# A change to a kernel

A Trainium2 kernel in Tile for eight cores. Each change is traced through the code before it is run; then its result is given, and at the end why.

## The inputs

From the reference program:

~~~python
kernel_name = 'mk_adaln_d1_jaxref_r8_edb1f9'
~~~

The reference program's inputs, by name, type and shape, before any split over the cores:

~~~text
L0_attn_x: bfloat16 [1, 2048, 256]
L0_attn_A_log: bfloat16 [256, 16]
L0_attn_D_param: bfloat16 [256]
L0_attn_x_proj_w: bfloat16 [160, 256]
L0_attn_dt_proj_w: bfloat16 [256, 128]
L0_attn_dt_proj_b: bfloat16 [256]
L0_ffn_gate_w: bfloat16 [704, 256]
L0_ffn_up_w: bfloat16 [704, 256]
L0_ffn_down_w: bfloat16 [256, 704]
L0_ffn_gate_s: bfloat16 [704]
L0_ffn_up_s: bfloat16 [704]
L0_ffn_down_s: bfloat16 [256]
L0_c: bfloat16 [1, 256]
L0_wmod: bfloat16 [256, 1536]
~~~

## The kernel

This version passes the check below.

~~~python
import numpy as np
import concourse.bass as bass
import concourse.tile as tile
from concourse import mybir
DT = mybir.dt
ALU = mybir.AluOpType
AF = mybir.ActivationFunctionType
AX = mybir.AxisListType
F32, BF = DT.float32, DT.bfloat16
NI = 704
IT = [(i * 128, 128) for i in range(5)] + [(640, 64)]
ALL = [list(range(8))]
def input_shard_spec():
    return {"L0_attn_x": (None, ("core_a", "core_b", "hbm"), None)}
def kernel(tc, ins, outs):
    nc = tc.nc
    V, S, P, T, Y = nc.vector, nc.scalar, nc.gpsimd, nc.tensor, nc.sync
    out = outs[0]
    x = ins["L0_attn_x"][0]
    mask_tab = nc.inline_tensor(np.tril(np.ones((8, 8), np.float32), -1), name="mask_tab")
    pid = nc.sync.partition_id()
    with tc.sbuf_pool(name="sb", bufs=1) as sb, tc.psum_pool(name="ps", bufs=1) as ps, \
            tc.tile_pool(name="dr", bufs=1, space=bass.MemoryType.DRAM) as dr:
        def t(shape, dt, name):
            return sb.tile(shape, dt, name=name)
        everyS = t([128, 8, 2], F32, "everyS")
        everyH = [t([128, 8, 16], F32, "everyH%d" % h) for h in range(2)]
        full = [t([128, 8, 256], BF, "full%d" % j) for j in range(2)]
        shared = [everyS[:], everyH[0][:], everyH[1][:], full[0][:], full[1][:]]
        eng = mybir.EngineType
        with tc.manual_schedule(engines={eng.PE, eng.DVE, eng.Activation, eng.Pool, eng.SP}):
            xt = t([128, 2, 256], BF, "xt")
            wmod = t([128, 2, 1536], BF, "wmod")
            ccol = t([128, 2], BF, "ccol")
            dtw = t([128, 2, 128], BF, "dtw")
            xpw = t([128, 256], BF, "xpw")
            bcw = t([32, 256], BF, "bcw")
            alog = t([128, 2, 16], BF, "alog")
            dtb = t([1, 256], BF, "dtb")
            dpar = t([128, 2], BF, "dpar")
            mask = t([128, 8], F32, "mask")
            sc = t([128, 2, 6], BF, "sc")
            dns = t([128, 2], BF, "dns")
            wn = {nm: t([128, 6, 256], BF, nm + "w") for nm in ("gate", "up")}
            dwn = t([128, 2, NI], BF, "dwn")
            ident = t([128, 128], BF, "ident")
            zeros = t([128, 512], BF, "zeros")
            ones = t([1, 256], BF, "ones")
            mhalf = t([128, 2], F32, "mhalf")
            dumi = t([1, 1], F32, "dumi")
            dumo = t([1, 8], F32, "dumo")
            apr = [t([128, 16, 128], F32, "apr%d" % h) for h in range(2)]
            hs = [t([128, 16, 128], BF, "hs%d" % h) for h in range(2)]
            E = [t([128, 16, 130], BF, "E%d" % h) for h in range(2)]
            wa = [t([128, 16, 128], BF, "wa%d" % h) for h in range(2)]
            qq = [t([128, 16, 128], BF, "qq%d" % h) for h in range(2)]
            ae = [t([128, 16, 128], BF, "ae%d" % h) for h in range(2)]
            G = [t([128, 16, 128], BF, "G%d" % h) for h in range(2)]
            ch = [[t([128, 16, 128], BF, "ch%d%d" % (h, j)) for j in range(2)] for h in range(2)]
            ec = [[t([128, 16, 128], BF, "ec%d%d" % (h, j)) for j in range(2)] for h in range(2)]
            sendH = [t([128, 16], F32, "sendH%d" % h) for h in range(2)]
            hc = [t([128, 16], F32, "hc%d" % h) for h in range(2)]
            hw = [t([128, 16, 8], F32, "hw%d" % h) for h in range(2)]
            dH = [t([128, 16, 128], BF, "dH%d" % h) for h in range(2)]
            W = t([128, 2, 16, 8], F32, "W")
            gT = {nm: t([128, 2, 768], BF, nm + "T") for nm in ("gate", "up")}
            py = [ps.tile([128, 256], F32, name="py%d" % j, tag="py%d" % j, bufs=1) for j in range(2)]
            def pa():
                return ps.tile([128, 512], F32, name="pa", tag="pa", bufs=3)
            def pb():
                return ps.tile([128, 512], F32, name="pb", tag="pb", bufs=2)
            def pm():
                return ps.tile([128, 512], F32, name="pm", tag="pm", bufs=1)
            def fl(ap):
                return ap.rearrange("p a b -> p (a b)")
            def diag(out_ap, col, n):
                P.affine_select(out=out_ap, in_=col.unsqueeze(2).to_broadcast([128, n, 128]), compare_op=ALU.is_equal,
                                fill=0.0, base=0, pattern=[[0, n], [-1, 128]], channel_multiplier=1)
            V.memset(sc[:], 0.0)
            wmv = ins["L0_wmod"].rearrange("(k p) n -> p k n", p=128)
            Y.dma_start(out=xt[:], in_=x.rearrange("(p two) d -> p two d", two=2))
            S.dma_start(out=dtw[:], in_=ins["L0_attn_dt_proj_w"].rearrange("(k p) r -> p k r", p=128))
            P.dma_start(out=alog[:], in_=ins["L0_attn_A_log"].rearrange("(k p) n -> p k n", p=128))
            Y.dma_start(out=ccol[:], in_=ins["L0_c"].rearrange("o (k p) -> p (o k)", p=128))
            Y.dma_start(out=xpw[:], in_=ins["L0_attn_x_proj_w"][0:128, :])
            Y.dma_start(out=wmod[:, :, 0:512], in_=wmv[:, :, 0:512])
            Y.dma_start(out=bcw[:], in_=ins["L0_attn_x_proj_w"][128:160, :])
            Y.dma_start(out=dtb[:], in_=ins["L0_attn_dt_proj_b"][:].unsqueeze(0))
            Y.dma_start(out=wmod[:, :, 512:1536], in_=wmv[:, :, 512:1536])
            Y.dma_start(out=dpar[:], in_=ins["L0_attn_D_param"].rearrange("(k p) -> p k", p=128))
            Y.dma_start(out=dns[:], in_=ins["L0_ffn_down_s"].rearrange("(k p) -> p k", p=128))
            for j, nm in enumerate(("gate_s", "up_s")):
                s_ = ins["L0_ffn_" + nm]
                Y.dma_start(out=sc[:, j, 0:5], in_=s_[0:640].rearrange("(a p) -> p a", p=128))
                Y.dma_start(out=sc[0:64, j, 5:6], in_=s_[640:704].rearrange("(p o) -> p o", o=1))
            Y.dma_start(out=mask[:], in_=mask_tab[bass.ds(pid, 1), :].to_broadcast([128, 8]))
            V.memset(ident[:], 0.0)
            V.memset(zeros[:], 0.0)
            V.memset(mhalf[:], -0.5)
            V.memset(dumi[:], 0.0)
            V.memset(ones[:], 1.0)
            S.activation(out=dumo[:, 0:1], in_=dumi[:], func=AF.Exp)
            P.affine_select(out=ident[:], in_=ident[:], compare_op=ALU.not_equal, fill=1.0, base=0,
                            pattern=[[-1, 128]], channel_multiplier=1)
            for h in range(2):
                P.memset(apr[h][:, :, 0:1], 0.0)
                P.memset(E[h][:, :, 0:1], 1.0)
                P.memset(ch[h][0][:, :, 0:1], 0.0)
            for nm in ("gate", "up"):
                P.memset(gT[nm][:, :, 704:768], 0.0)
            def warm(k):
                for _ in range(k):
                    p = pm()
                    T.matmul(p[:], zeros[:, 0:128], zeros[:], start=True, stop=True)
            for j in range(2):
                T.matmul(py[j][:], zeros[:, 0:128], zeros[:, 0:256], start=True, stop=False, skip_group_check=True)
            warm(3)
            st = t([128, 2, 6], F32, "st")
            mv = t([128, 2, 2], F32, "mv")
            ve = t([128, 2], F32, "ve")
            rs = t([128, 2], F32, "rs")
            xn = t([128, 2, 256], BF, "xn")
            sg = t([128, 2], F32, "sg")
            cs = t([128, 2], BF, "cs")
            mod = t([128, 6, 2], F32, "mod")
            Aexp = t([128, 2, 16], F32, "Aexp")
            An = t([128, 2, 16], BF, "An")
            dA = [t([128, 16, 128], BF, "dA%d" % h) for h in range(2)]
            def modul(lo, hi, c):
                p = pm()
                for m in range(lo, hi):
                    for h in range(2):
                        for k in range(2):
                            c0 = m * 256 + h * 128
                            T.matmul(p[:, m * 2 + h:m * 2 + h + 1], wmod[:, k, c0:c0 + 128], cs[:, k:k + 1],
                                     start=(k == 0), stop=(k == 1))
                V.tensor_copy(out=mod[:, lo:hi, :].rearrange("p a b -> p (a b)"), in_=p[:, lo * 2:hi * 2])
                V.tensor_scalar(out=mod[:, c, :], in0=mod[:, c, :], scalar1=1.0, scalar2=None, op0=ALU.add)
            for j in range(2):
                V.bn_stats(out=st[:, j, :], in_=xt[:, j, :])
            for j in range(2):
                V.bn_aggr(out=mv[:, j, :], in_=st[:, j, :])
            V.tensor_scalar(out=ve[:], in0=mv[:, :, 1], scalar1=1e-5, scalar2=None, op0=ALU.add)
            P.tensor_tensor(out=rs[:], in0=ve[:], in1=mhalf[:], op=ALU.pow)
            S.activation(out=sg[:], in_=ccol[:], func=AF.Exp, scale=-1.0)
            V.tensor_scalar(out=sg[:], in0=sg[:], scalar1=1.0, scalar2=None, op0=ALU.add)
            V.reciprocal(out=sg[:], in_=sg[:])
            V.tensor_tensor(out=cs[:], in0=sg[:], in1=ccol[:], op=ALU.mult)
            for j in range(2):
                V.tensor_scalar(out=xn[:, j, :], in0=xt[:, j, :], scalar1=mv[:, j, 0:1], scalar2=rs[:, j:j + 1],
                                op0=ALU.subtract, op1=ALU.mult)
            dtwT = t([128, 256], BF, "dtwT")
            pw = ps.tile([128, 2, 128], BF, name="pw", tag="pb", bufs=2)
            for k in range(2):
                T.transpose(pw[:, k, :], dtw[:, k, :], ident[:])
            S.copy(out=dtwT[:], in_=fl(pw[:]))
            warm(1)
            S.activation(out=Aexp[:], in_=alog[:], func=AF.Exp)
            V.tensor_scalar(out=An[:], in0=Aexp[:], scalar1=-1.0, scalar2=None, op0=ALU.mult)
            diag(dA[0][:], An[:, 0, :], 16)
            w2 = t([128, 2, 256], BF, "w2")
            pq = pb()
            for k in range(2):
                T.matmul(pq[:, k * 256:(k + 1) * 256], xpw[:, k * 128:(k + 1) * 128], dtwT[:], start=True, stop=True)
            S.copy(out=fl(w2[:]), in_=pq[:])
            S.activation(out=dumo[:, 1:2], in_=Aexp[0:1, 0, 0:1], func=AF.Softplus)
            warm(1)
            modul(0, 2, 1)
            wbc = t([128, 2, 32], BF, "wbc")
            pw2 = ps.tile([128, 2, 32], BF, name="pw2", tag="pb", bufs=2)
            for k in range(2):
                T.transpose(pw2[:, k, :], bcw[:, k * 128:(k + 1) * 128], ident[0:32, 0:32])
            px = ps.tile([128, 2, 256], BF, name="px", tag="pa", bufs=3)
            for j in range(2):
                for h in range(2):
                    T.transpose(px[:, h, j * 128:(j + 1) * 128], xn[:, j, h * 128:(h + 1) * 128], ident[:])
            pd = pb()
            for h in range(2):
                T.matmul(pd[:, h * 256:(h + 1) * 256], dtb[:, h * 128:(h + 1) * 128], ones[:], start=(h == 0), stop=False, skip_group_check=True)
            warm(1)
            hT = t([128, 2, 256], BF, "hT")
            V.tensor_scalar(out=hT[:, 0, :], in0=px[:, 0, :], scalar1=mod[:, 1, 0:1], scalar2=mod[:, 0, 0:1],
                            op0=ALU.mult, op1=ALU.add)
            V.tensor_scalar(out=hT[:, 1, :], in0=px[:, 1, :], scalar1=mod[:, 1, 1:2], scalar2=mod[:, 0, 1:2],
                            op0=ALU.mult, op1=ALU.add)
            V.tensor_copy(out=wbc[:], in_=pw2[:])
            pbt = pm()
            for j in range(2):
                for k in range(2):
                    T.matmul(pbt[:, j * 32:(j + 1) * 32], hT[:, k, j * 128:(j + 1) * 128], wbc[:, k, :],
                             start=(k == 0), stop=(k == 1))
            bct = t([128, 2, 32], BF, "bct")
            V.tensor_copy(out=fl(bct[:]), in_=pbt[:, 0:64])
            for k in range(2):
                for h in range(2):
                    T.matmul(pd[:, h * 256:(h + 1) * 256], w2[:, k, h * 128:(h + 1) * 128], hT[:, k, :], start=False, stop=(k == 1), skip_group_check=True)
            dl = t([128, 2, 256], BF, "dl")
            S.activation(out=fl(dl[:]), in_=pd[:], func=AF.Softplus)
            S.activation(out=dumo[:, 2:3], in_=dl[0:1, 0, 0:1], func=AF.Exp)
            pcc = pb()
            for k in range(2):
                T.matmul(pcc[0:16, 0:256], wbc[:, k, 16:32], hT[:, k, :], start=(k == 0), stop=(k == 1))
            cc16 = t([16, 256], BF, "cc16")
            M = [t([128, 16, 128], BF, "M%d" % j) for j in range(2)]
            for q in range(2):
                for j in (1, 0):
                    diag(M[j][:, q * 8:q * 8 + 8, :], bct[:, j, q * 8:q * 8 + 8], 8)
            dx = t([128, 2, 256], BF, "dx")
            dxt = t([128, 2, 256], BF, "dxt")
            dsum = t([128, 2, 128], BF, "dsum")
            Sb = t([128, 2, 128], BF, "Sb")
            sendS = t([128, 2], F32, "sendS")
            cbm = t([128, 16], F32, "cbm")
            cb = t([128, 1], F32, "cb")
            dcb = t([128, 128], BF, "dcb")
            dD = t([128, 2, 128], BF, "dD")
            gt = t([128, 2, 2], F32, "gt")
            gm = t([128, 2, 2], F32, "gm")
            dsf = t([128, 2], F32, "dsf")
            ddn = t([128, 2, 128], BF, "ddn")
            z = t([128, 2, 128], BF, "z")
            dga = t([128, 2, 128], BF, "dga")
            mga = t([128, 2, 8], F32, "mga")
            dpg = t([128, 2], F32, "dpg")
            dsc = t([128, 2, 6, 128], BF, "dsc")
            Sm = t([128, 2, 8], F32, "Sm")
            Sp = t([128, 2, 8], F32, "Sp")
            with tc.collective(replica_groups=ALL, shared_outs=shared, sems=5) as cc:
                def bcast(i, dst, srcap, acq):
                    cc.remote_dma_broadcast_einops(dst, srcap, remote_sem=cc.sems[i], repeat="R p f -> S p R f")
                    cc.wait_inc(cc.sems[i], 16, acquire=[acq])
                def A1(g):
                    h, ns = g // 4, slice((g % 4) * 4, (g % 4) * 4 + 4)
                    pe = pa()
                    T.matmul(pe[:], dl[:, h, 128:256], fl(dA[h][:, ns, :]), start=True, stop=True)
                    S.activation(out=fl(wa[h][:, ns, :]), in_=pe[:], func=AF.Exp)
                def A2(g):
                    h, ns = g // 4, slice((g % 4) * 4, (g % 4) * 4 + 4)
                    pe = pa()
                    for n in range(4):
                        T.matmul(pe[:, n * 128:(n + 1) * 128], dA[h][:, (g % 4) * 4 + n, :], dsum[:, h, :], start=True, stop=True)
                    S.activation(out=apr[h][:, ns, 1:128], in_=pe[:].rearrange("p (n k) -> p n k", n=4)[:, :, 1:128], func=AF.Exp)
                def Q(g):
                    h, ns = g // 4, slice((g % 4) * 4, (g % 4) * 4 + 4)
                    V.tensor_tensor(out=qq[h][:, ns, :], in0=wa[h][:, ns, :],
                                    in1=dxt[:, 0:1, h * 128:(h + 1) * 128].to_broadcast([128, 4, 128]), op=ALU.mult)
                pps = {}
                def PP(g):
                    h, ns = g // 4, slice((g % 4) * 4, (g % 4) * 4 + 4)
                    pp = pps[g] = pb()
                    T.matmul(pp[:], dxt[:, 1, h * 128:(h + 1) * 128], fl(M[1][:, ns, :]), start=True, stop=False, skip_group_check=True)
                    for n in range(4):
                        m = (g % 4) * 4 + n
                        T.matmul(pp[:, n * 128:(n + 1) * 128], qq[h][:, m, :], M[0][:, m, :], start=False, stop=(n == 3), skip_group_check=True)
                def SC(g):
                    h, ns = g // 4, slice((g % 4) * 4, (g % 4) * 4 + 4)
                    V.tensor_tensor_scan(out=fl(hs[h][:, ns, :]), data0=fl(apr[h][:, ns, :]), data1=pps[g][:],
                                         initial=0.0, op0=ALU.mult, op1=ALU.add)
                def P2(g):
                    h, ns = g // 4, slice((g % 4) * 4, (g % 4) * 4 + 4)
                    pe = pa()
                    for n in range(4):
                        T.matmul(pe[:, n * 128:(n + 1) * 128], dA[h][:, (g % 4) * 4 + n, :], dl[:, h, 0:128], start=True, stop=True)
                    S.activation(out=fl(ae[h][:, ns, :]), in_=pe[:], func=AF.Exp)
                    pe = pa()
                    for n in range(4):
                        T.matmul(pe[:, n * 128:(n + 1) * 128], dA[h][:, (g % 4) * 4 + n, :], Sb[:, h, :], start=True, stop=True)
                    S.activation(out=E[h][:, ns, 1:129], in_=pe[:].rearrange("p (n k) -> p n k", n=4), func=AF.Exp)
                def mul(e, o, a, b, n0, n1):
                    e.tensor_tensor(out=o[:, n0:n1, :], in0=a[:, n0:n1, :], in1=b[:, n0:n1, :], op=ALU.mult)
                CR = t([128, 16, 256], BF, "CR")
                Co, Ce = CR[:, :, 128:256], CR[:, :, 0:128]
                def mG(e, h, n0, n1):
                    mul(e, G[h], ae[h], Ce, n0, n1)
                def mEC(e, h, j, n0, n1):
                    if j:
                        mul(e, ec[h][1], E[h][:, :, 1:129], Co, n0, n1)
                    else:
                        mul(e, ec[h][0], E[h][:, :, 0:128], G[h], n0, n1)
                def mCH(e, h, j, n0, n1):
                    if j:
                        mul(e, ch[h][1], hs[h], Co, n0, n1)
                    else:
                        mul(e, ch[h][0][:, :, 1:128], hs[h][:, :, 0:127], G[h][:, :, 1:128], n0, n1)
                def carry(h):
                    V.tensor_tensor(out=hw[h][:], in0=W[:, h], in1=everyH[h][:].rearrange("p j n -> p n j"), op=ALU.mult)
                    V.tensor_reduce(out=hc[h][:], in_=hw[h][:], op=ALU.add, axis=AX.X)
                V.tensor_tensor(out=dx[:], in0=dl[:], in1=hT[:], op=ALU.mult)
                V.tensor_tensor(out=dsum[:], in0=dl[:, :, 0:128], in1=dl[:, :, 128:256], op=ALU.add)
                V.tensor_copy(out=cc16[:], in_=pcc[0:16, 0:256])
                for nm in ("gate", "up"):
                    Y.dma_start(out=wn[nm][:, 0:5, :], in_=ins["L0_ffn_%s_w" % nm][0:640, :].rearrange("(a p) d -> p a d", p=128))
                cdr = dr.tile([16, 256], BF, name="cdr")
                Y.dma_start(out=cdr[:], in_=cc16[:])
                Y.dma_start(out=CR[:], in_=cdr[:].unsqueeze(0).to_broadcast([128, 16, 256]))
                for nm in ("gate", "up"):
                    Y.dma_start(out=wn[nm][0:64, 5, :], in_=ins["L0_ffn_%s_w" % nm][640:704, :])
                Y.dma_start(out=dwn[:], in_=ins["L0_ffn_down_w"].rearrange("(k p) i -> p k i", p=128))
                A1(0)
                pdx = ps.tile([128, 2, 256], BF, name="pdx", tag="pm", bufs=1)
                for j in range(2):
                    for h in range(2):
                        T.transpose(pdx[:, j, h * 128:(h + 1) * 128], dx[:, h, j * 128:(j + 1) * 128], ident[:])
                V.tensor_copy(out=dxt[:], in_=pdx[:])
                A2(0)
                A1(1)
                A2(1)
                Q(0)
                V.tensor_tensor(out=cbm[:], in0=bct[:, 0, 0:16], in1=bct[:, 0, 16:32], op=ALU.mult)
                Q(1)
                V.tensor_reduce(out=cb[:], in_=cbm[:], op=ALU.add, axis=AX.X)
                A1(2)
                PP(0)
                SC(0)
                A2(2)
                PP(1)
                for h in range(2):
                    V.tensor_tensor_scan(out=Sb[:, h, :], data0=dsum[:, h, :], data1=zeros[:, 0:128], initial=0.0, op0=ALU.add, op1=ALU.add)
                V.tensor_copy(out=sendS[:], in_=Sb[:, :, 127])
                diag(dA[1][:], An[:, 1, :], 16)
                bcast(0, everyS[:], sendS[:], everyS[:])
                diag(dsc[:].rearrange("p a b c -> p (a b) c"), fl(sc[:]), 12)
                Q(2)
                SC(1)
                A1(3)
                A2(3)
                PP(2)
                modul(2, 6, 4)
                P2(0)
                Q(3)
                SC(2)
                V.tensor_scalar(out=gt[:], in0=mod[:].rearrange("p (a three) h -> p a three h", three=3)[:, :, 2, :], scalar1=0.0, scalar2=2.0,
                                op0=ALU.is_ge, op1=ALU.mult)
                V.scalar_tensor_tensor(out=gm[:], in0=mod[:].rearrange("p (a three) h -> p a three h", three=3)[:, :, 2, :], scalar=-1.0, in1=mod[:].rearrange("p (a three) h -> p a three h", three=3)[:, :, 2, :], op0=ALU.mult, op1=ALU.max)
                V.tensor_scalar(out=gm[:], in0=gm[:], scalar1=0.25, scalar2=None, op0=ALU.max)
                V.scalar_tensor_tensor(out=gt[:], in0=gt[:], scalar=-1.0, in1=gm[:], op0=ALU.add, op1=ALU.mult)
                PP(3)
                P2(1)
                A1(4)
                A2(4)
                V.tensor_tensor(out=dsf[:], in0=gt[:, 1, :], in1=dns[:], op=ALU.mult)
                V.tensor_tensor(out=dpg[:], in0=gt[:, 0, :], in1=dpar[:], op=ALU.mult)
                V.tensor_scalar(out=dcb[:], in0=ident[:], scalar1=cb[:], scalar2=None, op0=ALU.mult)
                V.tensor_tensor(out=Sm[:], in0=everyS[:].rearrange("p j h -> p h j"), in1=mask[:].unsqueeze(1).to_broadcast([128, 2, 8]), op=ALU.mult)
                for h in range(2):
                    V.tensor_scalar(out=mga[:, h, :], in0=mask[:], scalar1=gt[:, 0, h:h + 1], scalar2=None, op0=ALU.mult)
                    V.tensor_tensor_scan(out=Sp[:, h, :], data0=Sm[:, h, :], data1=zeros[:, 0:8], initial=0.0, op0=ALU.add, op1=ALU.add)
                SC(3)
                for h in range(2):
                    V.tensor_scalar(out=Sp[:, h, :], in0=Sp[:, h, :], scalar1=-1.0, scalar2=Sp[:, h, 7:8], op0=ALU.mult, op1=ALU.add)
                V.tensor_copy(out=sendH[0][:], in_=hs[0][:, :, 127])
                mG(P, 0, 0, 4)
                mG(P, 0, 4, 8)
                for h in range(2):
                    P.tensor_tensor(out=W[:, h], in0=An[:, h, :].unsqueeze(2).to_broadcast([128, 16, 8]),
                                    in1=Sp[:, h, :].unsqueeze(1).to_broadcast([128, 16, 8]), op=ALU.mult)
                bcast(1, everyH[0][:], sendH[0][:], everyH[0][:])
                P2(2)
                Q(4)
                PP(4)
                A1(5)
                A2(5)
                SC(4)
                mG(P, 0, 8, 12)
                diag(dga[:], gt[:, 0, :], 2)
                diag(dD[:], dpg[:], 2)
                diag(ddn[:], dsf[:], 2)
                P2(3)
                Q(5)
                PP(5)
                A1(6)
                A2(6)
                S.activation(out=W[:], in_=W[:], func=AF.Exp)
                for h in range(2):
                    P.tensor_tensor(out=W[:, h], in0=W[:, h], in1=mga[:, h:h + 1, :].to_broadcast([128, 16, 8]), op=ALU.mult)
                mG(P, 0, 12, 16)
                mEC(P, 0, 1, 0, 8)
                SC(5)
                pz = pm()
                for h in range(2):
                    T.matmul(pz[:, h * 128:(h + 1) * 128], dxt[:, 0, h * 128:(h + 1) * 128], dcb[:], start=True, stop=True)
                S.copy(out=fl(z[:]), in_=pz[:, 0:256])
                A1(7)
                Q(6)
                PP(6)
                A2(7)
                SC(6)
                P2(4)
                P2(5)
                Q(7)
                PP(7)
                carry(0)
                for j in range(2):
                    for h in range(2):
                        T.matmul(py[j][:, h * 128:(h + 1) * 128], hT[:, h, j * 128:(j + 1) * 128], dD[:, h, :], start=False, stop=False, skip_group_check=True)
                for h in range(2):
                    T.matmul(py[0][:, h * 128:(h + 1) * 128], z[:, h, :], dga[:, h, :], start=False, stop=False, skip_group_check=True)
                for j in range(2):
                    T.matmul(py[j][:], ident[:], xt[:, j, :], start=False, stop=False, skip_group_check=True)
                P2(6)
                P2(7)
                SC(7)
                V.tensor_copy(out=sendH[1][:], in_=hs[1][:, :, 127])
                bcast(2, everyH[1][:], sendH[1][:], everyH[1][:])
                diag(dH[0][:], hc[0][:], 16)
                mEC(P, 0, 1, 8, 16)
                def gprep(w_, nm, k):
                    for a, b in ((0, 4), (4, 6)):
                        pt = pa()
                        for it in range(a, b):
                            i0, isz = IT[it]
                            T.matmul(pt[:, i0 - a * 128:i0 - a * 128 + isz], wn[nm][0:isz, it, k * 128:(k + 1) * 128],
                                     dsc[0:isz, w_, it, 0:isz], start=True, stop=True)
                        e0 = min(b * 128, NI)
                        S.copy(out=gT[nm][:, k, a * 128:e0], in_=pt[:, 0:e0 - a * 128])
                dwT = t([128, 6, 256], BF, "dwT")
                def dprep(a):
                    pt = pa()
                    for it in range(a, a + 2):
                        i0, isz = IT[it]
                        for k in range(2):
                            c0 = (it - a) * 256 + k * 128
                            T.matmul(pt[0:isz, c0:c0 + 128], dwn[:, k, i0:i0 + isz], ddn[:, k, :], start=True, stop=True)
                    if a < 4:
                        S.copy(out=fl(dwT[:, a:a + 2, :]), in_=pt[:])
                    else:
                        S.copy(out=dwT[:, 4, :], in_=pt[:, 0:256])
                        S.copy(out=dwT[0:64, 5, :], in_=pt[0:64, 256:512])
                def ysum(h, j, a, rhs, last=False):
                    for n in range(16):
                        T.matmul(py[j][:, h * 128:(h + 1) * 128], a[:, n, :], rhs[:, h, :] if rhs is dga else rhs[:, n, :], start=False,
                                 stop=(last and n == 15), skip_group_check=True)
                mCH(V, 1, 1, 0, 16)
                gprep(0, "gate", 0)
                mCH(V, 0, 1, 0, 16)
                ysum(1, 1, ch[1][1], dga)
                gprep(0, "gate", 1)
                mEC(V, 1, 1, 0, 16)
                ysum(0, 1, ch[0][1], dga)
                gprep(1, "up", 0)
                mCH(V, 0, 0, 0, 16)
                ysum(0, 1, ec[0][1], dH[0])
                carry(1)
                diag(dH[1][:, 8:16, :], hc[1][:, 8:16], 8)
                for n in range(8):
                    if n < 4:
                        V.tensor_scalar(out=dH[1][:, n, :], in0=ident[:], scalar1=hc[1][:, n:n + 1], scalar2=None, op0=ALU.mult)
                    else:
                        S.activation(out=dH[1][:, n, :], in_=ident[:], func=AF.Copy, scale=hc[1][:, n:n + 1])
                mG(P, 1, 0, 4)
                mG(P, 1, 4, 8)
                ysum(1, 1, ec[1][1], dH[1], True)
                gprep(1, "up", 1)
                dprep(0)
                dprep(2)
                dprep(4)
                S.activation(out=dumo[:, 3:4], in_=E[1][0:1, 15, 100:101], func=AF.Silu)
                ysum(0, 0, ch[0][0], dga)
                x1 = t([128, 2, 256], F32, "x1")
                st2 = t([128, 2, 6], F32, "st2")
                mv2 = t([128, 2, 2], F32, "mv2")
                rs2 = t([128, 2], F32, "rs2")
                xn2 = t([128, 2, 256], BF, "xn2")
                h2 = [[t([128, 128], BF, "h2%d%d" % (j, h)) for h in range(2)] for j in range(2)]
                sil = t([128, 2, 6, 128], BF, "sil")
                hd = t([128, 2, 6, 128], BF, "hd")
                res = t([128, 2, 256], BF, "res")
                ov = out[0].rearrange("(r p two) d -> p r two d", r=8, two=2)
                def x1stat(j):
                    V.bn_stats(out=st2[:, j, :], in_=py[j][:])
                    V.bn_aggr(out=mv2[:, j, :], in_=st2[:, j, :])
                    V.tensor_scalar(out=rs2[:, j:j + 1], in0=mv2[:, j, 1:2], scalar1=1e-5, scalar2=None, op0=ALU.add)
                    P.tensor_tensor(out=rs2[:, j:j + 1], in0=rs2[:, j:j + 1], in1=mhalf[:, 0:1], op=ALU.pow)
                    S.copy(out=x1[:, j, :], in_=py[j][:])
                def xnorm(j):
                    V.tensor_scalar(out=xn2[:, j, :], in0=py[j][:], scalar1=mv2[:, j, 0:1], scalar2=rs2[:, j:j + 1],
                                    op0=ALU.subtract, op1=ALU.mult)
                    pt = ps.tile([128, 2, 128], BF, name="pt", tag="pb", bufs=2)
                    for h in range(2):
                        T.transpose(pt[:, h, :], xn2[:, j, h * 128:(h + 1) * 128], ident[:])
                    V.tensor_scalar(out=h2[j][0][:], in0=pt[:, 0, :], scalar1=mod[:, 4, 0:1], scalar2=mod[:, 3, 0:1],
                                    op0=ALU.mult, op1=ALU.add)
                    V.tensor_scalar(out=h2[j][1][:], in0=pt[:, 1, :], scalar1=mod[:, 4, 1:2], scalar2=mod[:, 3, 1:2],
                                    op0=ALU.mult, op1=ALU.add)
                pgs = {}
                def GU(j, a):
                    pg = pgs[j, a] = pa()
                    for g_, nm in enumerate(("gate", "up")):
                        for it in range(a, a + 2):
                            c0 = (g_ * 2 + it - a) * 128
                            for k in range(2):
                                T.matmul(pg[:, c0:c0 + 128], gT[nm][:, k, it * 128:(it + 1) * 128], h2[j][k][:], start=(k == 0), stop=(k == 1))
                    S.activation(out=fl(sil[:, j, a:a + 2, :]), in_=pg[:, 0:256], func=AF.Silu)
                def HD(j, a):
                    V.tensor_tensor(out=fl(hd[:, j, a:a + 2, :]), in0=fl(sil[:, j, a:a + 2, :]), in1=pgs[j, a][:, 256:512], op=ALU.mult)
                pos = {}
                def DN(j, a, b):
                    if a == 0:
                        pos[j] = pb()
                    for it in range(a, b):
                        isz = IT[it][1]
                        T.matmul(pos[j][:, 0:256], hd[0:isz, j, it, :], dwT[0:isz, it, :], start=(it == 0), stop=(it == 5))
                def FIN(j):
                    V.tensor_tensor(out=res[:, j, :], in0=pos[j][:, 0:256], in1=x1[:, j, :], op=ALU.add)
                    bcast(4 - j, full[j][:], res[:, j, :], full[j][:])
                    Y.dma_start(out=ov[:, :, j, :], in_=full[j][:])
                mEC(V, 0, 0, 0, 16)
                x1stat(1)
                mG(V, 1, 8, 16)
                ysum(0, 0, ec[0][0], dH[0])
                warm(2)
                xnorm(1)
                mCH(V, 1, 0, 0, 16)
                GU(1, 0)
                GU(1, 2)
                GU(1, 4)
                HD(1, 0)
                HD(1, 2)
                HD(1, 4)
                ysum(1, 0, ch[1][0], dga)
                mEC(V, 1, 0, 0, 16)
                DN(1, 0, 6)
                ysum(1, 0, ec[1][0], dH[1], True)
                x1stat(0)
                FIN(1)
                warm(3)
                xnorm(0)
                GU(0, 0)
                GU(0, 2)
                GU(0, 4)
                HD(0, 0)
                HD(0, 2)
                DN(0, 0, 4)
                HD(0, 4)
                DN(0, 4, 6)
                FIN(0)
~~~

## The check

Each version is built for the chip and then run in the instruction-level simulator with its race detector on. The run must end, and the outputs must be finite and agree with the reference within bounds. A version can fail by a data race, a semaphore race, a deadlock, NaN or inf, wrong values, a read of memory that it has not written, or a refusal by the build. The simulator fills memory that was never written with NaN and refuses most reads of bytes that still belong to an earlier tile. Tile gives a tile its slot at its first write; tiles of one tag take their slots in the order in which the code first writes them, while other ready work may be reordered; a deadlock over slots is found when the kernel is built.

## Change 1, to the kernel above

~~~diff
--- before.py
+++ after.py
@@ -134,6 +134,8 @@
                             c0 = m * 256 + h * 128
                             T.matmul(p[:, m * 2 + h:m * 2 + h + 1], wmod[:, k, c0:c0 + 128], cs[:, k:k + 1],
                                      start=(k == 0), stop=(k == 1))
+                return p
+            def modev(p, lo, hi, c):
                 V.tensor_copy(out=mod[:, lo:hi, :].rearrange("p a b -> p (a b)"), in_=p[:, lo * 2:hi * 2])
                 V.tensor_scalar(out=mod[:, c, :], in0=mod[:, c, :], scalar1=1.0, scalar2=None, op0=ALU.add)
             for j in range(2):
@@ -164,47 +166,11 @@
                 T.matmul(pq[:, k * 256:(k + 1) * 256], xpw[:, k * 128:(k + 1) * 128], dtwT[:], start=True, stop=True)
             S.copy(out=fl(w2[:]), in_=pq[:])
             S.activation(out=dumo[:, 1:2], in_=Aexp[0:1, 0, 0:1], func=AF.Softplus)
-            warm(1)
-            modul(0, 2, 1)
+            modev(modul(0, 2, 1), 0, 2, 1)
             wbc = t([128, 2, 32], BF, "wbc")
             pw2 = ps.tile([128, 2, 32], BF, name="pw2", tag="pb", bufs=2)
             for k in range(2):
                 T.transpose(pw2[:, k, :], bcw[:, k * 128:(k + 1) * 128], ident[0:32, 0:32])
-            px = ps.tile([128, 2, 256], BF, name="px", tag="pa", bufs=3)
-            for j in range(2):
-                for h in range(2):
-                    T.transpose(px[:, h, j * 128:(j + 1) * 128], xn[:, j, h * 128:(h + 1) * 128], ident[:])
-            pd = pb()
-            for h in range(2):
-                T.matmul(pd[:, h * 256:(h + 1) * 256], dtb[:, h * 128:(h + 1) * 128], ones[:], start=(h == 0), stop=False, skip_group_check=True)
-            warm(1)
-            hT = t([128, 2, 256], BF, "hT")
-            V.tensor_scalar(out=hT[:, 0, :], in0=px[:, 0, :], scalar1=mod[:, 1, 0:1], scalar2=mod[:, 0, 0:1],
-                            op0=ALU.mult, op1=ALU.add)
-            V.tensor_scalar(out=hT[:, 1, :], in0=px[:, 1, :], scalar1=mod[:, 1, 1:2], scalar2=mod[:, 0, 1:2],
-                            op0=ALU.mult, op1=ALU.add)
-            V.tensor_copy(out=wbc[:], in_=pw2[:])
-            pbt = pm()
-            for j in range(2):
-                for k in range(2):
-                    T.matmul(pbt[:, j * 32:(j + 1) * 32], hT[:, k, j * 128:(j + 1) * 128], wbc[:, k, :],
-                             start=(k == 0), stop=(k == 1))
-            bct = t([128, 2, 32], BF, "bct")
-            V.tensor_copy(out=fl(bct[:]), in_=pbt[:, 0:64])
-            for k in range(2):
-                for h in range(2):
-                    T.matmul(pd[:, h * 256:(h + 1) * 256], w2[:, k, h * 128:(h + 1) * 128], hT[:, k, :], start=False, stop=(k == 1), skip_group_check=True)
-            dl = t([128, 2, 256], BF, "dl")
-            S.activation(out=fl(dl[:]), in_=pd[:], func=AF.Softplus)
-            S.activation(out=dumo[:, 2:3], in_=dl[0:1, 0, 0:1], func=AF.Exp)
-            pcc = pb()
-            for k in range(2):
-                T.matmul(pcc[0:16, 0:256], wbc[:, k, 16:32], hT[:, k, :], start=(k == 0), stop=(k == 1))
-            cc16 = t([16, 256], BF, "cc16")
-            M = [t([128, 16, 128], BF, "M%d" % j) for j in range(2)]
-            for q in range(2):
-                for j in (1, 0):
-                    diag(M[j][:, q * 8:q * 8 + 8, :], bct[:, j, q * 8:q * 8 + 8], 8)
             dx = t([128, 2, 256], BF, "dx")
             dxt = t([128, 2, 256], BF, "dxt")
             dsum = t([128, 2, 128], BF, "dsum")
@@ -225,6 +191,47 @@
             dsc = t([128, 2, 6, 128], BF, "dsc")
             Sm = t([128, 2, 8], F32, "Sm")
             Sp = t([128, 2, 8], F32, "Sp")
+            px = ps.tile([128, 2, 256], BF, name="px", tag="pa", bufs=3)
+            for j in range(2):
+                for h in range(2):
+                    T.transpose(px[:, h, j * 128:(j + 1) * 128], xn[:, j, h * 128:(h + 1) * 128], ident[:])
+            pd = pb()
+            for h in range(2):
+                T.matmul(pd[:, h * 256:(h + 1) * 256], dtb[:, h * 128:(h + 1) * 128], ones[:], start=(h == 0), stop=False, skip_group_check=True)
+            pmo = modul(2, 6, 4)
+            hT = t([128, 2, 256], BF, "hT")
+            V.tensor_scalar(out=hT[:, 0, :], in0=px[:, 0, :], scalar1=mod[:, 1, 0:1], scalar2=mod[:, 0, 0:1],
+                            op0=ALU.mult, op1=ALU.add)
+            V.tensor_scalar(out=hT[:, 1, :], in0=px[:, 1, :], scalar1=mod[:, 1, 1:2], scalar2=mod[:, 0, 1:2],
+                            op0=ALU.mult, op1=ALU.add)
+            V.tensor_copy(out=wbc[:], in_=pw2[:])
+            pbt = pm()
+            for j in range(2):
+                for k in range(2):
+                    T.matmul(pbt[:, j * 32:(j + 1) * 32], hT[:, k, j * 128:(j + 1) * 128], wbc[:, k, :],
+                             start=(k == 0), stop=(k == 1))
+            bct = t([128, 2, 32], BF, "bct")
+            V.tensor_copy(out=fl(bct[:]), in_=pbt[:, 0:64])
+            modev(pmo, 2, 6, 4)
+            V.tensor_scalar(out=gt[:], in0=mod[:].rearrange("p (a three) h -> p a three h", three=3)[:, :, 2, :], scalar1=0.0, scalar2=2.0, op0=ALU.is_ge, op1=ALU.mult)
+            V.scalar_tensor_tensor(out=gm[:], in0=mod[:].rearrange("p (a three) h -> p a three h", three=3)[:, :, 2, :], scalar=-1.0, in1=mod[:].rearrange("p (a three) h -> p a three h", three=3)[:, :, 2, :], op0=ALU.mult, op1=ALU.max)
+            V.tensor_tensor(out=cbm[:], in0=bct[:, 0, 0:16], in1=bct[:, 0, 16:32], op=ALU.mult)
+            V.tensor_scalar(out=gm[:], in0=gm[:], scalar1=0.25, scalar2=None, op0=ALU.max)
+            V.tensor_reduce(out=cb[:], in_=cbm[:], op=ALU.add, axis=AX.X)
+            V.scalar_tensor_tensor(out=gt[:], in0=gt[:], scalar=-1.0, in1=gm[:], op0=ALU.add, op1=ALU.mult)
+            for k in range(2):
+                for h in range(2):
+                    T.matmul(pd[:, h * 256:(h + 1) * 256], w2[:, k, h * 128:(h + 1) * 128], hT[:, k, :], start=False, stop=(k == 1), skip_group_check=True)
+            dl = t([128, 2, 256], BF, "dl")
+            S.activation(out=fl(dl[:]), in_=pd[:], func=AF.Softplus)
+            S.activation(out=dumo[:, 2:3], in_=dl[0:1, 0, 0:1], func=AF.Exp)
+            pcc = pb()
+            for k in range(2):
+                T.matmul(pcc[0:16, 0:256], wbc[:, k, 16:32], hT[:, k, :], start=(k == 0), stop=(k == 1))
+            cc16 = t([16, 256], BF, "cc16")
+            M = [t([128, 16, 128], BF, "M%d" % j) for j in range(2)]
+            for q, j in ((0, 1), (0, 0), (1, 1)):
+                diag(M[j][:, q * 8:q * 8 + 8, :], bct[:, j, q * 8:q * 8 + 8], 8)
             with tc.collective(replica_groups=ALL, shared_outs=shared, sems=5) as cc:
                 def bcast(i, dst, srcap, acq):
                     cc.remote_dma_broadcast_einops(dst, srcap, remote_sem=cc.sems[i], repeat="R p f -> S p R f")
@@ -256,16 +263,17 @@
                     h, ns = g // 4, slice((g % 4) * 4, (g % 4) * 4 + 4)
                     V.tensor_tensor_scan(out=fl(hs[h][:, ns, :]), data0=fl(apr[h][:, ns, :]), data1=pps[g][:],
                                          initial=0.0, op0=ALU.mult, op1=ALU.add)
-                def P2(g):
-                    h, ns = g // 4, slice((g % 4) * 4, (g % 4) * 4 + 4)
+                def P2x(g, rhs, o):
                     pe = pa()
                     for n in range(4):
-                        T.matmul(pe[:, n * 128:(n + 1) * 128], dA[h][:, (g % 4) * 4 + n, :], dl[:, h, 0:128], start=True, stop=True)
-                    S.activation(out=fl(ae[h][:, ns, :]), in_=pe[:], func=AF.Exp)
-                    pe = pa()
-                    for n in range(4):
-                        T.matmul(pe[:, n * 128:(n + 1) * 128], dA[h][:, (g % 4) * 4 + n, :], Sb[:, h, :], start=True, stop=True)
-                    S.activation(out=E[h][:, ns, 1:129], in_=pe[:].rearrange("p (n k) -> p n k", n=4), func=AF.Exp)
+                        T.matmul(pe[:, n * 128:(n + 1) * 128], dA[g // 4][:, (g % 4) * 4 + n, :], rhs, start=True, stop=True)
+                    S.activation(out=o, in_=pe[:].rearrange("p (n k) -> p n k", n=4), func=AF.Exp)
+                def P2a(g):
+                    h, ns = g // 4, slice((g % 4) * 4, (g % 4) * 4 + 4)
+                    P2x(g, dl[:, h, 0:128], ae[h][:, ns, :])
+                def P2b(g):
+                    h, ns = g // 4, slice((g % 4) * 4, (g % 4) * 4 + 4)
+                    P2x(g, Sb[:, h, :], E[h][:, ns, 1:129])
                 def mul(e, o, a, b, n0, n1):
                     e.tensor_tensor(out=o[:, n0:n1, :], in0=a[:, n0:n1, :], in1=b[:, n0:n1, :], op=ALU.mult)
                 CR = t([128, 16, 256], BF, "CR")
@@ -285,8 +293,6 @@
                 def carry(h):
                     V.tensor_tensor(out=hw[h][:], in0=W[:, h], in1=everyH[h][:].rearrange("p j n -> p n j"), op=ALU.mult)
                     V.tensor_reduce(out=hc[h][:], in_=hw[h][:], op=ALU.add, axis=AX.X)
-                V.tensor_tensor(out=dx[:], in0=dl[:], in1=hT[:], op=ALU.mult)
-                V.tensor_tensor(out=dsum[:], in0=dl[:, :, 0:128], in1=dl[:, :, 128:256], op=ALU.add)
                 V.tensor_copy(out=cc16[:], in_=pcc[0:16, 0:256])
                 for nm in ("gate", "up"):
                     Y.dma_start(out=wn[nm][:, 0:5, :], in_=ins["L0_ffn_%s_w" % nm][0:640, :].rearrange("(a p) d -> p a d", p=128))
@@ -296,100 +302,112 @@
                 for nm in ("gate", "up"):
                     Y.dma_start(out=wn[nm][0:64, 5, :], in_=ins["L0_ffn_%s_w" % nm][640:704, :])
                 Y.dma_start(out=dwn[:], in_=ins["L0_ffn_down_w"].rearrange("(k p) i -> p k i", p=128))
+                V.tensor_tensor(out=dx[:], in0=dl[:], in1=hT[:], op=ALU.mult)
+                V.tensor_tensor(out=dsum[:], in0=dl[:, :, 0:128], in1=dl[:, :, 128:256], op=ALU.add)
+                def SB(h):
+                    V.tensor_tensor_scan(out=Sb[:, h, :], data0=dsum[:, h, :], data1=zeros[:, 0:128], initial=0.0, op0=ALU.add, op1=ALU.add)
+                SB(0)
                 A1(0)
                 pdx = ps.tile([128, 2, 256], BF, name="pdx", tag="pm", bufs=1)
                 for j in range(2):
                     for h in range(2):
                         T.transpose(pdx[:, j, h * 128:(h + 1) * 128], dx[:, h, j * 128:(j + 1) * 128], ident[:])
                 V.tensor_copy(out=dxt[:], in_=pdx[:])
+                SB(1)
+                V.tensor_copy(out=sendS[:], in_=Sb[:, :, 127])
+                bcast(0, everyS[:], sendS[:], everyS[:])
+                diag(M[0][:, 8:16, :], bct[:, 0, 8:16], 8)
+                diag(dA[1][:], An[:, 1, :], 16)
+                diag(dsc[:].rearrange("p a b c -> p (a b) c"), fl(sc[:]), 12)
                 A2(0)
                 A1(1)
                 A2(1)
+                A1(2)
                 Q(0)
-                V.tensor_tensor(out=cbm[:], in0=bct[:, 0, 0:16], in1=bct[:, 0, 16:32], op=ALU.mult)
-                Q(1)
-                V.tensor_reduce(out=cb[:], in_=cbm[:], op=ALU.add, axis=AX.X)
-                A1(2)
-                PP(0)
-                SC(0)
-                A2(2)
-                PP(1)
-                for h in range(2):
-                    V.tensor_tensor_scan(out=Sb[:, h, :], data0=dsum[:, h, :], data1=zeros[:, 0:128], initial=0.0, op0=ALU.add, op1=ALU.add)
-                V.tensor_copy(out=sendS[:], in_=Sb[:, :, 127])
-                diag(dA[1][:], An[:, 1, :], 16)
-                bcast(0, everyS[:], sendS[:], everyS[:])
-                diag(dsc[:].rearrange("p a b c -> p (a b) c"), fl(sc[:]), 12)
-                Q(2)
-                SC(1)
-                A1(3)
-                A2(3)
-                PP(2)
-                modul(2, 6, 4)
-                P2(0)
-                Q(3)
-                SC(2)
-                V.tensor_scalar(out=gt[:], in0=mod[:].rearrange("p (a three) h -> p a three h", three=3)[:, :, 2, :], scalar1=0.0, scalar2=2.0,
-                                op0=ALU.is_ge, op1=ALU.mult)
-                V.scalar_tensor_tensor(out=gm[:], in0=mod[:].rearrange("p (a three) h -> p a three h", three=3)[:, :, 2, :], scalar=-1.0, in1=mod[:].rearrange("p (a three) h -> p a three h", three=3)[:, :, 2, :], op0=ALU.mult, op1=ALU.max)
-                V.tensor_scalar(out=gm[:], in0=gm[:], scalar1=0.25, scalar2=None, op0=ALU.max)
-                V.scalar_tensor_tensor(out=gt[:], in0=gt[:], scalar=-1.0, in1=gm[:], op0=ALU.add, op1=ALU.mult)
-                PP(3)
-                P2(1)
-                A1(4)
-                A2(4)
                 V.tensor_tensor(out=dsf[:], in0=gt[:, 1, :], in1=dns[:], op=ALU.mult)
                 V.tensor_tensor(out=dpg[:], in0=gt[:, 0, :], in1=dpar[:], op=ALU.mult)
                 V.tensor_scalar(out=dcb[:], in0=ident[:], scalar1=cb[:], scalar2=None, op0=ALU.mult)
-                V.tensor_tensor(out=Sm[:], in0=everyS[:].rearrange("p j h -> p h j"), in1=mask[:].unsqueeze(1).to_broadcast([128, 2, 8]), op=ALU.mult)
-                for h in range(2):
-                    V.tensor_scalar(out=mga[:, h, :], in0=mask[:], scalar1=gt[:, 0, h:h + 1], scalar2=None, op0=ALU.mult)
-                    V.tensor_tensor_scan(out=Sp[:, h, :], data0=Sm[:, h, :], data1=zeros[:, 0:8], initial=0.0, op0=ALU.add, op1=ALU.add)
-                SC(3)
-                for h in range(2):
-                    V.tensor_scalar(out=Sp[:, h, :], in0=Sp[:, h, :], scalar1=-1.0, scalar2=Sp[:, h, 7:8], op0=ALU.mult, op1=ALU.add)
-                V.tensor_copy(out=sendH[0][:], in_=hs[0][:, :, 127])
-                mG(P, 0, 0, 4)
-                mG(P, 0, 4, 8)
-                for h in range(2):
-                    P.tensor_tensor(out=W[:, h], in0=An[:, h, :].unsqueeze(2).to_broadcast([128, 16, 8]),
-                                    in1=Sp[:, h, :].unsqueeze(1).to_broadcast([128, 16, 8]), op=ALU.mult)
-                bcast(1, everyH[0][:], sendH[0][:], everyH[0][:])
-                P2(2)
-                Q(4)
-                PP(4)
-                A1(5)
-                A2(5)
-                SC(4)
-                mG(P, 0, 8, 12)
                 diag(dga[:], gt[:, 0, :], 2)
                 diag(dD[:], dpg[:], 2)
                 diag(ddn[:], dsf[:], 2)
-                P2(3)
+                Q(1)
+                PP(0)
+                A2(2)
+                A1(3)
+                SC(0)
+                PP(1)
+                A2(3)
+                Q(2)
+                SC(1)
+                P2a(0)
+                P2b(0)
+                PP(2)
+                A1(4)
+                A2(4)
+                Q(3)
+                SC(2)
+                P2a(1)
+                PP(3)
+                P2b(1)
+                V.tensor_tensor(out=Sm[:], in0=everyS[:].rearrange("p j h -> p h j"), in1=mask[:].unsqueeze(1).to_broadcast([128, 2, 8]), op=ALU.mult)
+                for h in range(2):
+                    V.tensor_scalar(out=mga[:, h, :], in0=mask[:], scalar1=gt[:, 0, h:h + 1], scalar2=None, op0=ALU.mult)
+                    V.tensor_tensor_scan(out=Sp[:, h, :], data0=Sm[:, h, :], data1=zeros[:, 0:8], initial=0.0, op0=ALU.add, op1=ALU.add)
+                Q(4)
+                for h in range(2):
+                    V.tensor_scalar(out=Sp[:, h, :], in0=Sp[:, h, :], scalar1=-1.0, scalar2=Sp[:, h, 7:8], op0=ALU.mult, op1=ALU.add)
+                for h in range(2):
+                    P.tensor_tensor(out=W[:, h], in0=An[:, h, :].unsqueeze(2).to_broadcast([128, 16, 8]),
+                                    in1=Sp[:, h, :].unsqueeze(1).to_broadcast([128, 16, 8]), op=ALU.mult)
+                mG(P, 0, 0, 4)
+                SC(3)
+                V.tensor_copy(out=sendH[0][:], in_=hs[0][:, :, 127])
+                bcast(1, everyH[0][:], sendH[0][:], everyH[0][:])
+                mG(P, 0, 4, 8)
+                A1(5)
+                A2(5)
+                PP(4)
+                P2a(2)
+                P2b(2)
+                S.activation(out=W[:], in_=W[:], func=AF.Exp)
+                for h in range(2):
+                    P.tensor_tensor(out=W[:, h], in0=W[:, h], in1=mga[:, h:h + 1, :].to_broadcast([128, 16, 8]), op=ALU.mult)
+                mG(P, 0, 8, 12)
                 Q(5)
+                SC(4)
+                A1(6)
                 PP(5)
-                A1(6)
                 A2(6)
-                S.activation(out=W[:], in_=W[:], func=AF.Exp)
-                for h in range(2):
-                    P.tensor_tensor(out=W[:, h], in0=W[:, h], in1=mga[:, h:h + 1, :].to_broadcast([128, 16, 8]), op=ALU.mult)
+                P2a(3)
+                P2b(3)
                 mG(P, 0, 12, 16)
                 mEC(P, 0, 1, 0, 8)
+                Q(6)
                 SC(5)
-                pz = pm()
-                for h in range(2):
-                    T.matmul(pz[:, h * 128:(h + 1) * 128], dxt[:, 0, h * 128:(h + 1) * 128], dcb[:], start=True, stop=True)
-                S.copy(out=fl(z[:]), in_=pz[:, 0:256])
+                PP(6)
                 A1(7)
-                Q(6)
-                PP(6)
                 A2(7)
+                P2a(4)
+                P2b(4)
+                Q(7)
                 SC(6)
-                P2(4)
-                P2(5)
-                Q(7)
                 PP(7)
                 carry(0)
+                SC(7)
+                V.tensor_copy(out=sendH[1][:], in_=hs[1][:, :, 127])
+                diag(dH[0][:], hc[0][:], 16)
+                bcast(2, everyH[1][:], sendH[1][:], everyH[1][:])
+                mEC(P, 0, 1, 8, 16)
+                pz = pm()
+                for h in range(2):
+                    T.matmul(pz[:, h * 128:(h + 1) * 128], dxt[:, 0, h * 128:(h + 1) * 128], dcb[:], start=True, stop=True)
+                P2a(5)
+                P2b(5)
+                P2a(6)
+                P2b(6)
+                S.copy(out=fl(z[:]), in_=pz[:, 0:256])
+                P2a(7)
+                P2b(7)
                 for j in range(2):
                     for h in range(2):
                         T.matmul(py[j][:, h * 128:(h + 1) * 128], hT[:, h, j * 128:(j + 1) * 128], dD[:, h, :], start=False, stop=False, skip_group_check=True)
@@ -397,13 +415,6 @@
                     T.matmul(py[0][:, h * 128:(h + 1) * 128], z[:, h, :], dga[:, h, :], start=False, stop=False, skip_group_check=True)
                 for j in range(2):
                     T.matmul(py[j][:], ident[:], xt[:, j, :], start=False, stop=False, skip_group_check=True)
-                P2(6)
-                P2(7)
-                SC(7)
-                V.tensor_copy(out=sendH[1][:], in_=hs[1][:, :, 127])
-                bcast(2, everyH[1][:], sendH[1][:], everyH[1][:])
-                diag(dH[0][:], hc[0][:], 16)
-                mEC(P, 0, 1, 8, 16)
                 def gprep(w_, nm, k):
                     for a, b in ((0, 4), (4, 6)):
                         pt = pa()
~~~

### Trace

**Step 1. The diff, hunk by hunk.**
- `modul` now ends in `return p`. Its two Vector instructions move into `modev(p, lo, hi, c)`. Tag "pm", buffer `mod`.
- `warm(1)` goes. `modev(modul(0, 2, 1), 0, 2, 1)` replaces `modul(0, 2, 1)`.
- The block `px` to `diag(M...)` moves below the small tile declarations. In it, `warm(1)` becomes `pmo = modul(2, 6, 4)`, and `modev(pmo, 2, 6, 4)` follows the copy into `bct`. The `gt`, `gm`, `cbm` and `cb` arithmetic moves here. Only three of the four `M` diags stay.
- `P2` is split into `P2x`, `P2a` and `P2b` (tag "pa").
- `dx` and `dsum` move after the loads. `SB(h)` takes over the `Sb` scans.
- The middle is reordered: `bcast(0)`, the last `M` diag, `dA[1]`, `dsc`, `dga`, `dD`, `ddn`, the A1/A2/Q/PP/SC sequence, `W`, `mG`, `carry(0)`, `bcast(1)`, `bcast(2)` and `pz`.
- The old P2(6), P2(7), SC(7), `bcast(2)`, `diag(dH[0])` and `mEC` lines after the `py` matmuls are removed.

**Step 2. PSUM budget.** `py0` and `py1` take one bank each, "pa" takes 3, "pb" 2 and "pm" 1. That is 8 banks, all that a partition has by the Trainium skill's PSUM page. The diff changes no `bufs`, so "pm" still has exactly one slot.

**Step 3. First use of the split function.** `modev(modul(0, 2, 1), 0, 2, 1)` writes columns 0 to 3 of a "pm" tile on T. V then reads `p[:, 0:4]` into `mod[:, 0:2, :]` and adds 1 to `mod[:, 1, :]`. The tile's last reader stands directly behind its writers, and no other "pm" tile is written between them. The slot comes free as before.

**Step 4. Second use: who holds the "pm" slot?** The lines in code order are:
1. T: `pmo = modul(2, 6, 4)`, for m = 2 to 5, columns 4 to 11, 16 matmuls. It takes the single slot once the first `modul` tile is released.
2. V: the two `tensor_scalar` writes of `hT`, then the copy into `wbc`.
3. T: `pbt = pm()`, with its first matmul into `pbt[:, 0:32]`.
4. V: `V.tensor_copy(out=fl(bct[:]), in_=pbt[:, 0:64])`.
5. V: `modev(pmo, 2, 6, 4)`, whose first instruction reads `pmo[:, 4:12]`.

Can `pbt` be given a slot at line 3? The tag has one slot and `pmo` holds it. A tile is released only after all its accessors, and line 5 is an accessor of `pmo`. So the first matmul of `pbt` waits for line 5.

**Step 5. Can line 5 run before line 4?** The data would allow it: `modev` reads `pmo` and writes `mod[:, 2:6, :]`, while line 4 touches only `pbt` and `bct`. The question is the order on V. The whole region stands under `tc.manual_schedule(engines={eng.PE, eng.DVE, eng.Activation, eng.Pool, eng.SP})`, which names all five engines and so, by its name and argument, keeps each one in the written order. The body of `manual_schedule` is not printed. The Trainium skill's PSUM page adds that the VectorE queue is strict FIFO, so an instruction that waits at its head is not overtaken.

With the written order the cycle is:
- T: the first `pbt` matmul waits for the release of `pmo`.
- The release of `pmo` waits for the V copy in `modev`.
- That copy stands behind the V copy into `bct`.
- The copy into `bct` waits for the `pbt` matmuls.

No other engine can break this. S and P neither read nor write `pmo` or `pbt`. Giving `pbt` the slot first is excluded too, because tiles of one tag are first written in code order.

**Step 6. Did the old code have this shape?** At this place it had `warm(1)`, a "pm" tile with no reader, whose accessors are all on T and before `pbt`. The old `modul(2, 6, 4)` stood after PP(2) with its evacuation directly behind it, so no "pm" tile stayed unread across another's first write. The new text is the first such overlap.

**Step 7. Tag "pb".** The order is `pw`, `pq`, `pw2`, `pd`, `pcc`, then PP(0) onward. `pcc` needs `pw2` released, and the `wbc` copy stands earlier. PP(0) needs `pd`, read by the Softplus on S. PP(1) needs `pcc`, read by the `cc16` copy. PP(2) follows SC(0), PP(4) follows SC(3), and PP(7) follows SC(5) and SC(6). Two slots suffice, with no crossing.

**Step 8. Tag "pa".** `px` is read by the `hT` writes. Each A1, A2 and P2x reads its tile on S directly behind its matmuls. GU(1, 0), GU(1, 2) and GU(1, 4) hold three tiles before HD(1, 0), which is exactly three slots and is unchanged.

**Step 9. Moved reads and their writers.**
- `gt` and `gm` read `mod[:, 2, :]` and `mod[:, 5, :]`, written by `modev(pmo, ...)` just above.
- `cb` is written before `dcb`, and `gt` before `dsf`, `dpg`, `dga` and `mga`.
- `M[0][:, 8:16, :]` is written on P before PP(2) reads planes 8 to 11.
- `dA[1]` is written before A1(4).
- `Sb` is complete before `sendS` and before P2b(0).
- `mG(P, 0, 0, 4)` follows P2a(0), `mG(P, 0, 4, 8)` follows P2a(1), `mG(P, 0, 8, 12)` follows P2a(2), and 12 to 16 follows P2a(3).
- `mEC(P, 0, 1, 0, 8)` follows P2b(0) and P2b(1), and 8 to 16 follows P2b(3).
- `z` is copied before its matmul into `py[0]`.

Each name has its writer earlier in the text.

**Step 10. Broadcasts.** Semaphores 0, 1 and 2 keep one use each, waiting for 16. `everyS` is read in `Sm` after `bcast(0)`, `everyH[0]` in `carry(0)` after `bcast(1)`, and `everyH[1]` in `carry(1)` after `bcast(2)`. `diag(dH[0])` now precedes `bcast(2)` on P and needs `hc[0]`, which depends only on `bcast(1)`. There is no cross-core cycle here.

**Step 11. New access pattern.** `P2x` writes a three-dimensional `ae[h][:, ns, :]` from a rearranged `pe`, 4 by 128 on both sides. That is ScalarE reading PSUM and writing SBUF, which is legal.

**Step 12. Weighing.** The one fault found is in steps 4 and 5: the only "pm" slot is held by `pmo` while `pbt` needs it, and the read that frees it stands behind a read of `pbt` on the same Vector queue. It precedes the collective and does not depend on timing. The forecast is a deadlock over slots, met when the kernel is built. What could save the version is the scheduler hoisting `modev` above the `bct` copy, which an all-engine manual schedule makes unlikely.

Verdict before the run: it deadlocks (chance of passing: 6 in 100).

### Result

The version deadlocked.

~~~text
concourse.bass_interp.DeadlockException: Deadlock detected!
Tile pm_313 (needed by I-314, InstMatmult from kernel.py::211) is waiting for a slot of tag 'pm' (without tag= or offset=, a tile's tag is its name) of pool 'ps' (bufs=1); all of that tag's slots are held by pm_292.
If the tiles on a line above must be live at the same time, raise bufs= for their tag or give some of them another tag.
Core 0, ins I-315, InstMatmult from kernel.py::211 deadlocked waiting for instruction I-314, InstMatmult from kernel.py::211 to start in instruction I-315
Core 0, ins I-316, InstMatmult from kernel.py::211 deadlocked waiting for instruction I-315, InstMatmult from kernel.py::211 to start in instruction I-316
Core 0, ins I-319, InstTensorCopy from kernel.py::214 deadlocked waiting for instruction I-315, InstMatmult from kernel.py::211 to complete in instruction I-319
Core 0, ins I-319, InstTensorCopy from kernel.py::214 deadlocked waiting for instruction I-317, InstMatmult from kernel.py::211 to complete in instruction I-319
Core 0, ins I-320, InstTensorCopy from kernel.py::139 deadlocked waiting for instruction I-319, InstTensorCopy from kernel.py::214 to start in instruction I-320
Core 0, ins I-321, InstTensorScalarPtr from kernel.py::140 deadlocked waiting for instruction I-320, InstTensorCopy from kernel.py::139 to complete in instruction I-321
Core 0, ins I-322, InstTensorScalarPtr from kernel.py::216 deadlocked waiting for instruction I-320, InstTensorCopy from kernel.py::139 to complete in instruction I-322
Core 0, ins I-322, InstTensorScalarPtr from kernel.py::216 deadlocked waiting for instruction I-321, InstTens
~~~

## Trying a fix

Steps 4 and 5 found it: `pm_292` is `pmo`, `pm_313` is `pbt`, first written by I-314. I-319 is the `bct` copy, and I-320, the `modev` copy that would free `pmo`, waits behind it. The printed message is cut at I-322.

~~~diff
--- before.py
+++ after.py
@@ -206,4 +206,5 @@
                             op0=ALU.mult, op1=ALU.add)
             V.tensor_copy(out=wbc[:], in_=pw2[:])
+            modev(pmo, 2, 6, 4)
             pbt = pm()
             for j in range(2):
@@ -213,5 +214,4 @@
             bct = t([128, 2, 32], BF, "bct")
             V.tensor_copy(out=fl(bct[:]), in_=pbt[:, 0:64])
-            modev(pmo, 2, 6, 4)
             V.tensor_scalar(out=gt[:], in0=mod[:].rearrange("p (a three) h -> p a three h", three=3)[:, :, 2, :], scalar1=0.0, scalar2=2.0, op0=ALU.is_ge, op1=ALU.mult)
             V.scalar_tensor_tensor(out=gm[:], in0=mod[:].rearrange("p (a three) h -> p a three h", three=3)[:, :, 2, :], scalar=-1.0, in1=mod[:].rearrange("p (a three) h -> p a three h", three=3)[:, :, 2, :], op0=ALU.mult, op1=ALU.max)
~~~

`modev` now reads `pmo` before any instruction on `pbt` is written, so the single "pm" slot comes free without needing the `bct` copy. `gt` and `gm` still follow `modev`, and the early `modul(2, 6, 4)` stays. No bank is added. `pdx` and `pz` each have their reader before the next "pm" tile. The remaining risk is a fault in the reordered middle that the early deadlock hid; recounting "pa" and "pb" shows none. Chance of passing: 90 in 100.

The patched version passed the check.

The run confirms that with `modev` before `pbt` the check passes, on no chip. The patch cures the fault for the check and keeps the early `modul(2, 6, 4)`. It gives up one placement of the change: the copy into `bct` now waits for the `modev` copy. The first `pbt` matmul waits for that copy through the slot, as it did in change 1. Putting `modev` between the `pbt` matmuls and the `bct` copy gives the same Vector order; no run tried that.

## Why change 1 failed

The rule that decides the case comes from the message: two tiles of one tag that must be live together need two slots. With one slot and each engine kept in the written order, the last read of the earlier tile must not stand behind anything on its own engine that needs the later one.

In the passing kernel `modul(2, 6, 4)` also used `pm()`, but its copy stood directly behind its matmuls. The tile before `pbt` came from `warm(1)` and had no reader.

On a chip. The build stops while the instructions are being ordered, so no program exists and nothing reaches a chip.

The trace in hindsight. The forecast of the trace was right, and steps 4 and 5 decided it. The release of `pmo` waiting for the copy in `modev` is read from the code and not printed. One sentence of step 10 is false: `hc[0]` does not depend only on `bcast(1)`. `carry(0)` also reads `W`, which is made from `Sp`, `Sm` and `everyS`, so it depends on `bcast(0)` too. Both broadcasts stand before `diag(dH[0])` and neither needs `bcast(2)`, so the step's conclusion holds. Step 5 rested on the unprinted body of `manual_schedule`, read from its name and argument; the message settles that doubt, and with it the one left in step 12, since the copy in `modev` waits for the `bct` copy "to start". The orders checked in steps 7 to 10 are the same in the patched version, which passed.

To carry over. When a PSUM helper is split into a matmul part and a later evacuation under a manual schedule, list every tile of its tag first written between the two. Where the tag's `bufs` leaves no slot for one of them until the evacuation is done, nothing that the evacuation must wait for, on its own engine or on another, may need that tile.
